# A change to a kernel

A Trainium2 kernel in Tile for eight cores. Each change is traced through the code before it is run; then its result is given, and at the end why.

## The inputs

From the reference program:

~~~python
kernel_name = 'mk_prb_d1_jaxref_r4_2d4126'
~~~

The reference program's inputs, by name, type and shape, before any split over the cores:

~~~text
L0_attn_x: bfloat16 [8, 512, 256]
L0_attn_W_q: bfloat16 [256, 256]
L0_attn_b_q: bfloat16 [256]
L0_attn_W_k: bfloat16 [256, 256]
L0_attn_b_k: bfloat16 [256]
L0_attn_W_v: bfloat16 [256, 256]
L0_attn_b_v: bfloat16 [256]
L0_attn_W_o: bfloat16 [256, 256]
L0_attn_b_o: bfloat16 [256]
L0_attn_rel_k_table: bfloat16 [5, 16]
L0_attn_rel_v_table: bfloat16 [5, 16]
L0_ffn_W_r: bfloat16 [256, 256]
L0_ffn_W_k: bfloat16 [256, 256]
L0_ffn_W_v: bfloat16 [256, 256]
L0_ffn_mu_r: bfloat16 [256]
L0_ffn_mu_k: bfloat16 [256]
~~~

## The kernel

This version passes the check below.

~~~python
import ml_dtypes
import numpy as np
import concourse.replica_groups as rg
from concourse import mybir
from concourse.libnrt import PhysicalAddress
ET = mybir.EngineType
AF = mybir.ActivationFunctionType
ALU = mybir.AluOpType
BF = mybir.dt.bfloat16
F32 = mybir.dt.float32
NCORES = 8
NJ = 4
ORDER = """
warm bn0 mab ag0 mask sq0 bn1 rc0 ag1 xn0 sq1 bcol tbl rc1 tr0 xn1 bn3 tr1 eT0 ag3 ebc eT1 K0 bn2 Q0 eK0 Q1
qA0 vb K1 V0 ag2 eQ1 qB0 rs2 eK1 SC0 qA1 SC1 rvd E0 eV0 misc xn2 wtv xn3 E1 M0 qB1 tr2 emisc qf0 SC2 R eT2 SC3
E2 M1 pdA0 AV0 Q2 pdA1 ewv E3 M2 SC4 eQ2 dgA E4 K2 ma0 qA2 SC5 eK2 wtr peA AV1 E5 V2 qB2 M4 wtk abr0 SC6 abr1
SC7 abk0 E6 abrs pdB0 rr00 eV2 E7 rr01 abk1 pem M5 SC8 mm0 rr10 th0 abks SC9 ma1 E8 rr11 pdB1 M7 md0 kk00 th1
nr0 SC10 nm0 E9 mm1 kk01 ma2 AV4 AV2 E10 ek0 M3 SC11 dgB ma3 E11 AV5 ek20 SC12 M6 AV3 md1 E12 kk10 nr1 M8 SC13
nm1 M9 kk11 peB E13 SC14 ek1 AV8 AV11 mm3 E14 AV10 ek21 SC15 E15 M13 kv0 mm2 SC16 eF0 ot0 E16 AV7 M12 AV6 pz0
AV9 ot1 SC17 M16 SC18 eO1 E17 eO0 md2 pj0 E18 nr2 kv1 M17 yo0 SC19 nm2 X0 pz1 eF1 E19 pj1 AV13 AV14 yo1 AV15
AV17 X1 AV12 md30 AV18 nr30 ot2 AV16 nm30 md31 eO2 AV19 ot30 pz2 nr31 pj2 eO30 pz3 nm31 pj30 yo2 ot31 eO31 X2
pj31 yo3 X3
"""
NC_ = 128 + 8 + 2 + 2
def input_shard_spec():
    return {"L0_attn_x": (("core_a", "core_b", "hbm"), None, None)}
def _consts():
    c = np.zeros((128, NC_), np.float32)
    p = np.arange(128)
    c[p, p] = 1.0
    c[p, 128 + p // 16] = 1.0
    c[:, 136] = (p // 16) % 2 == 0
    c[:, 137] = (p // 16) % 2 == 1
    c[0, 138:140] = -1.0
    c[1, 138] = 1.0
    c[2, 139] = 1.0
    return c.astype(ml_dtypes.bfloat16)
def _addr(arm, rank):
    base = arm.logical - arm.logical % NCORES
    return PhysicalAddress.from_phys(rg.logical_to_physical_core_id(base + rank, trn_type="TRN2"))
def kernel(tc, ins, outs):
    nc = tc.nc
    x, out = ins["L0_attn_x"], outs[0]
    W = {k: ins["L0_attn_W_" + k] for k in "qkvo"}
    B = {k: ins["L0_attn_b_" + k] for k in "qkvo"}
    FW = {k: ins["L0_ffn_W_" + k] for k in "rkv"}
    mu = {k: ins["L0_ffn_mu_" + k] for k in "rk"}
    rk, rv = ins["L0_attn_rel_k_table"], ins["L0_attn_rel_v_table"]
    cdram = nc.inline_tensor(_consts(), name="kconsts")
    V, S, G, T = nc.vector, nc.scalar, nc.gpsimd, nc.tensor
    with (
        tc.sbuf_pool(name="sb", bufs=1) as sb,
        tc.psum_pool(name="pss", bufs=2) as pss,
        tc.psum_pool(name="pso", bufs=1) as pso,
        tc.psum_pool(name="psm", bufs=3) as psm,
        tc.manual_schedule(),
    ):
        def tl(shape, name, dt=BF):
            return sb.tile(shape, dt, name=name)
        def pm(shape, name, dt=F32):
            return psm.tile(shape, dt, name=name, tag="m")
        every = [tl([128, NCORES, 256], f"every{j}") for j in range(NJ)]
        Y = [tl([128, 256], f"y{j}") for j in range(NJ)]
        X = tl([128, 4, 256], "X")
        cst = tl([128, NC_], "cst")
        rows = tl([1, 2, 256], "rows")
        bvb, bo0, rvb = tl([128, 256], "bvb"), tl([128, 256], "bo0"), tl([128, 48], "rvb")
        rkrep = tl([5, 8, 16], "rkrep")
        w = {k: tl([128, 2, 256], "w" + k) for k in "qkvo"}
        fw = {k: tl([128, 2, 256], "fw" + k) for k in "rkv"}
        ident, b8, D = cst[:, 0:128], cst[:, 128:136], cst[0:5, 138:140]
        xv = x[0].rearrange("(j p) c -> p j c", p=128)
        def ld(e, t, src):
            e.dma_start(out=t, in_=src)
        def wsrc(a):
            return a[:, :].rearrange("(a p) d -> p a d", p=128)
        def row(e, i, src):
            ld(e, rows[:, i], src[:].unsqueeze(0))
        ones = tl([128, 512], "ones")
        bqk = tl([128, 2, 2, 128], "bqk")
        V.memset(bqk[:], 0.0)
        G.memset(bo0[:], 0.0)
        S.preload_act_table_set("sqrt_and_others")
        ld(nc.sync, X[:, 0], xv[:, 0])
        ld(nc.scalar, cst[:], cdram[:, :])
        ld(nc.sync, X[:, 1], xv[:, 1])
        ld(nc.sync, w["k"][:], wsrc(W["k"]))
        ld(nc.sync, w["q"][:], wsrc(W["q"]))
        ld(nc.sync, X[:, 2:4], xv[:, 2:4])
        ld(G, bqk[0:1, 1].rearrange("p a b -> p (a b)"), B["k"][:].unsqueeze(0))
        ld(G, bqk[0:1, 0].rearrange("p a b -> p (a b)"), B["q"][:].unsqueeze(0))
        ld(G, bqk[1:2, 1].rearrange("p a (h d) -> p (a h) d", d=16), rk[0:1, :].unsqueeze(1).to_broadcast([1, 16, 16]))
        ld(nc.sync, w["v"][:], wsrc(W["v"]))
        ld(nc.sync, bvb[:], B["v"][:].unsqueeze(0).to_broadcast([128, 256]))
        ld(nc.sync, rvb[:], rv[0:3, :].rearrange("r d -> (r d)").unsqueeze(0).to_broadcast([128, 48]))
        ld(nc.sync, fw["r"][:], wsrc(FW["r"]))
        ld(nc.sync, fw["k"][:], wsrc(FW["k"]))
        row(nc.sync, 0, mu["r"])
        row(nc.sync, 1, mu["k"])
        ld(nc.sync, rkrep[:], rk[:, :].unsqueeze(1).to_broadcast([5, 8, 16]))
        ld(nc.sync, fw["v"][:], wsrc(FW["v"]))
        wov = W["o"][:, :].rearrange("(t g r) d -> t r g d", t=2, g=2)
        for t in range(2):
            ld(nc.sync, w["o"][64 * t : 64 * t + 64], wov[t])
        ld(nc.sync, bo0[0:1], B["o"][:].unsqueeze(0))
        with tc.collective(
            replica_groups=[list(range(NCORES))], shared_outs=[e[:] for e in every], sems=NJ
        ) as cc:
            xnT = tl([128, 2, 514], "xnT")
            KT = tl([128, 2, 514], "KT")
            QAB = tl([128, 2, 2, 512], "QAB")
            VV = tl([128, 4, 2, 16, 17], "VV")
            maskA = tl([128, 2, 256], "maskA")
            eps = tl([128, 1], "eps", F32)
            vb = tl([128, 16, 16], "vb")
            nhalf = tl([128, 2], "nhalf", F32)
            okm = tl([128, 2, 128], "okm", mybir.dt.uint16)
            rvd = tl([128, 2, 17], "rvd")
            OT = tl([128, 4, 2, 128], "OT")
            warm = tl([128, 512], "warm")
            V.memset(warm[:], 0.0)
            V.memset(ones[:], 1.0)
            V.memset(eps[:], 1e-5)
            G.memset(nhalf[:], -0.5)
            G.memset(xnT[:, :, 0:2], 0.0)
            G.memset(KT[:, :, 0:2], 0.0)
            G.memset(VV[:, :, 1, :, 16:17], 1.0)
            G.memset(VV[0:1, 0, 0], 0.0)
            G.memset(rvd[:, :, 16:17], 0.0)
            G.memset(okm[:], 1)
            G.memset(OT[:], 0.0)
            def warmup(n):
                ps = pss.tile([128, 2, 512], F32, name="pswarm", tag="s")
                for i in range(n):
                    T.matmul(ps[:, i % 2], lhsT=warm[:, 0:128], rhs=warm[:], start=True, stop=True, skip_group_check=True)
            st = tl([128, 4, 6], "st", F32)
            mv = tl([128, 4, 2], "mv", F32)
            ve = tl([128, 4], "ve", F32)
            rstd = tl([128, 4], "rstd", F32)
            nmr = tl([128, 4], "nmr", F32)
            xn = tl([128, 4, 256], "xn")
            def stats(j):
                V.bn_stats(st[:, j], X[:, j])
                V.bn_aggr(mv[:, j], st[:, j])
            def rs(j0, n):
                s = slice(j0, j0 + n)
                G.tensor_scalar(ve[:, s], mv[:, s, 1], 1e-5, None, ALU.add)
                G.tensor_tensor(rstd[:, s], ve[:, s], nhalf[:, 0:n], ALU.pow)
            def rs_act(j):
                S.activation(ve[:, j : j + 1], mv[:, j, 1:2], AF.Sqrt, bias=eps[:])
            def xnorm(j):
                V.tensor_scalar(xn[:, j], X[:, j], mv[:, j, 0:1], rstd[:, j : j + 1], ALU.subtract, ALU.mult)
            def xnorm_act(j):
                G.tensor_scalar(nmr[:, j : j + 1], mv[:, j, 0:1], rstd[:, j : j + 1], -1.0, ALU.mult, ALU.mult)
                S.activation(xn[:, j], X[:, j], AF.Identity, bias=nmr[:, j : j + 1], scale=rstd[:, j : j + 1])
            psT_ = {}
            def tr(j0, n):
                ps = psT_[j0] = pm([128, 2, n * 128], "psT", BF)
                for j in range(j0, j0 + n):
                    for c in range(2):
                        T.transpose(
                            ps[:, c, 128 * (j - j0) : 128 * (j - j0) + 128], xn[:, j, 128 * c : 128 * c + 128], ident
                        )
            def eT(j0, n):
                V.tensor_copy(xnT[:, :, 2 + 128 * j0 : 2 + 128 * (j0 + n)], psT_[j0][:])
            mAB = tl([128, 2], "mAB", F32)
            def qk_mm(nm, ps, j0, n):
                bi = "qk".index(nm)
                for t in range(2):
                    if j0 == 0:
                        T.matmul(ps[:, t], lhsT=bqk[:, bi, t], rhs=ones[:, 0 : 128 * n], start=True, stop=False)
                    for c in range(2):
                        T.matmul(
                            ps[:, t], lhsT=w[nm][:, c, 128 * t : 128 * t + 128],
                            rhs=xnT[:, c, 2 + 128 * j0 : 2 + 128 * (j0 + n)], start=(j0 > 0 and c == 0), stop=(c == 1),
                        )
            Qf = tl([128, 2, 512], "Qf")
            bcol = tl([128, 2, 2], "bcol", F32)
            def bcol_pe():
                ps = ps_["bcol"] = pm([128, 2, 2], "psbc")
                for i in range(2):
                    for t in range(2):
                        T.matmul(
                            ps[:, i, t : t + 1], lhsT=bqk[:, i, t], rhs=ones[:, 0:1], start=True, stop=True,
                            skip_group_check=True,
                        )
            def e_bcol():
                V.tensor_copy(bcol[:], ps_["bcol"][:])
            ps_ = {}
            def qk_pe(nm, j0, n):
                if nm == "k" and j0 == 0:
                    ps_["qk0"] = pss.tile([128, 2, 512], F32, name="psqk0", tag="s")
                if j0 == 0:
                    p = ps_["qk0"][:, "kq".index(nm), 0:256].rearrange("p (a b) -> p a b", a=2)
                else:
                    p = pm([128, 2, 128 * n], "ps" + nm)[:]
                ps_[nm, j0] = p
                qk_mm(nm, p, j0, n)
            def ev_k(j0, n):
                s = slice(2 + 128 * j0, 2 + 128 * (j0 + n))
                if j0 == 0:
                    V.tensor_copy(KT[:, :, s], ps_["k", j0])
                else:
                    for t in range(2):
                        V.tensor_scalar(KT[:, t, s], ps_["k", j0][:, t], bcol[:, 1, t : t + 1], None, ALU.add)
            def ev_q(j0, n):
                s = slice(128 * j0, 128 * (j0 + n))
                for t in range(2):
                    V.tensor_scalar(Qf[:, t, s], ps_["q", j0][:, t], bcol[:, 0, t : t + 1], None, ALU.add)
            def q_a(j0, n):
                s = slice(128 * j0, 128 * (j0 + n))
                V.tensor_tensor(QAB[:, 0, :, s], Qf[:, :, s], maskA[:, :, 0 : 128 * n], ALU.mult)
            def q_b(j0, n):
                s = slice(128 * j0, 128 * (j0 + n))
                V.tensor_tensor(QAB[:, 1, :, s], Qf[:, :, s], QAB[:, 0, :, s], ALU.subtract)
            U = [(0, 0, 0), (0, 0, 1)]
            U += [(1, 1, 0), (1, 1, 1), (0, 1, 0), (0, 1, 1)]
            U += [(k, 2, t) for k in (2, 1, 0) for t in range(2)]
            U += [(k, 3, t) for t in range(2) for k in (3, 2, 0, 1)]
            PT = {u: tl([128, 8, 128], f"PT{u[0]}{u[1]}{u[2]}") for u in U}
            pst_ = {}
            def score(u):
                k, j, gp = u
                ps = pss.tile([128, 2, 2, 256], F32, name="pssc", tag="s")
                for t in range(2):
                    for b in range(2):
                        r = 64 * gp + 32 * b
                        T.matmul(
                            ps[:, b, t],
                            lhsT=KT[r : r + 32, t, 2 + 128 * k : 130 + 128 * k],
                            rhs=QAB[r : r + 32, :, t, 128 * j : 128 * j + 128],
                            start=True, stop=True, skip_group_check=True,
                        )
                pst_[u] = ps
            def expu(u):
                k, j, gp = u
                S.activation(
                    PT[u][:].rearrange("p h q -> p (h q)"), pst_[u][:].rearrange("p b t x -> p (b t x)"), AF.Exp, scale=0.25
                )
            def maskp(u):
                k, j, gp = u
                if k == j:
                    G.affine_select(
                        PT[u][:], PT[u][:], [[0, 8], [1, 128]], ALU.is_ge, 0.0, base=-2, channel_multiplier=-1
                    )
                elif k == j - 1:
                    a = PT[u][96:128, :, 0:1]
                    G.affine_select(a, a, [[0, 8], [0, 1]], ALU.is_ge, 0.0, base=30, channel_multiplier=-1)
            po = {}
            def av(u):
                k, j, gp = u
                first = j not in po
                if first:
                    po[j] = pso.tile([128, 272], F32, name="po", tag="o")
                for t in range(2):
                    for b in range(2):
                        for e in range(2):
                            h = 8 * gp + 4 * t + 2 * b + e
                            T.matmul(
                                po[j][:, 17 * h : 17 * h + 17], lhsT=PT[u][:, 4 * b + 2 * t + e],
                                rhs=VV[:, k, 1, h], start=(first and t + b + e == 0), stop=False,
                                skip_group_check=True,
                            )
            def av_md(j, gp=None):
                hs = slice(0, 16) if gp is None else slice(8 * gp, 8 * gp + 8)
                for m in range(2):
                    T.matmul(
                        po[j][:, 17 * hs.start : 17 * hs.stop], lhsT=ident,
                        rhs=md[:, j, m, hs].rearrange("p h d -> p (h d)"),
                        start=False, stop=(m == 1), skip_group_check=True,
                    )
            def hperm(a):
                return a.rearrange("p (t g r) -> p g t r", t=2, g=2)
            def vproj(jp):
                ps = ps_["v", jp] = pm([128, 2, 256], "psv")
                for jj in range(2):
                    j = 2 * jp + jj
                    for c in range(2):
                        T.matmul(
                            ps[:, jj], lhsT=xnT[:, c, 2 + 128 * j : 130 + 128 * j], rhs=hperm(w["v"][:, c]),
                            start=(c == 0), stop=(c == 1),
                        )
            def eV(jp):
                ps = ps_["v", jp]
                V.tensor_tensor(
                    VV[:, 2 * jp : 2 * jp + 2, 1, :, 0:16], ps[:].rearrange("p j (h d) -> p j h d", d=16),
                    vb[:].unsqueeze(1).to_broadcast([128, 2, 16, 16]), ALU.add,
                )
                j0 = 2 * jp
                nc.sync.dma_start(out=VV[1:128, j0 : j0 + 2, 0], in_=VV[0:127, j0 : j0 + 2, 1])
                lo = max(j0, 1)
                nc.sync.dma_start(out=VV[0:1, lo : j0 + 2, 0], in_=VV[127:128, lo - 1 : j0 + 1, 1])
            rd = tl([128, 6], "rd", F32)
            R = tl([128, 2, 8], "R")
            def misc_b():
                ps = ps_["misc"] = pm([128, 8], "psmisc")
                T.matmul(ps[:, 0:2], lhsT=rkrep[:].rearrange("r h d -> r (h d)"), rhs=D, start=True, stop=True)
                for wi in range(2):
                    for c in range(2):
                        T.matmul(
                            ps[:, 2 + 2 * wi + c : 3 + 2 * wi + c], lhsT=rows[:, wi, 128 * c : 128 * c + 128],
                            rhs=ones[0:1, 0:1], start=True, stop=True,
                        )
            def e_misc():
                V.tensor_copy(rd[:], ps_["misc"][:, 0:6])
            def mk_R():
                for m in range(2):
                    V.tensor_scalar(R[:, m], b8, rd[:, m : m + 1], None, ALU.mult)
            pd = tl([128, 2, 2, 512], "pd")
            pe = tl([128, 4, 2, 16], "pe")
            md = tl([128, 4, 2, 16, 17], "md")
            def pdm(hf, m):
                s = slice(256 * hf, 256 * hf + 256)
                V.tensor_tensor(
                    pd[:, m, :, s], Qf[:, :, s], KT[:, :, 1 + m + 256 * hf : 257 + m + 256 * hf], ALU.mult
                )
            def diag_pe(hf):
                ps = pm([128, 2, 2, 16], "pst")
                for jj in range(2):
                    j = 2 * hf + jj
                    s = slice(128 * j, 128 * j + 128)
                    for m in range(2):
                        for t in range(2):
                            o = ps[:, jj, m].rearrange("p (g t r) -> p g t r", g=2, t=2)[:, :, t]
                            T.matmul(o, lhsT=pd[:, m, t, s], rhs=b8, start=True, stop=False, skip_group_check=True)
                            T.matmul(o, lhsT=Qf[:, t, s], rhs=R[:, m], start=False, stop=True, skip_group_check=True)
                ps_["pst", hf] = ps
            def pexp(hf):
                S.activation(pe[:, 2 * hf : 2 * hf + 2], ps_["pst", hf][:], AF.Exp, scale=0.25)
            def md_add(j):
                V.tensor_tensor(md[:, j], VV[:, j], rvd[:].unsqueeze(2).to_broadcast([128, 2, 16, 17]), ALU.add)
            def md_mul(j):
                G.tensor_tensor(md[:, j], md[:, j], pe[:, j].unsqueeze(3).to_broadcast([128, 2, 16, 17]), ALU.mult)
            rl = tl([128, 4, 16], "rl", F32)
            On = tl([128, 4, 16, 16], "On")
            def pov(j):
                return po[j][:].rearrange("p (h d) -> p h d", d=17)
            def nrec(j, hs):
                V.reciprocal(rl[:, j, hs], pov(j)[:, hs, 16])
            def nmul(j, hs):
                V.tensor_tensor(
                    On[:, j, hs], pov(j)[:, hs, 0:16],
                    rl[:, j, hs].unsqueeze(2).to_broadcast([128, hs.stop - hs.start, 16]), ALU.mult,
                )
            def ot(j, cs):
                ps = ps_["ot", j, cs[0]] = pm([128, len(cs), 128], "pot", BF)
                for i, c in enumerate(cs):
                    T.transpose(ps[:, i], On[:, j, 8 * c : 8 * c + 8, :].rearrange("p h d -> p (h d)"), ident)
            def eO(j, cs):
                n = len(cs)
                V.copy_predicated(OT[:, j, cs[0] : cs[0] + n], okm[:, 0:n], ps_["ot", j, cs[0]][:])
            py = {}
            def proj0(j):
                py[j] = pm([128, 256], "py")
                T.matmul(py[j][:], lhsT=ones[:, 0:128], rhs=bo0[:], start=True, stop=False)
                T.matmul(py[j][:], lhsT=ident, rhs=X[:, j], start=False, stop=False)
            def proj(j, cs):
                for c in cs:
                    T.matmul(py[j][:], lhsT=OT[:, j, c], rhs=w["o"][:, c], start=False, stop=(c == 1))
            def yout(j):
                V.tensor_tensor(Y[j][:], py[j][:], F[:, j], ALU.add)
            ov = out[:, :, :].rearrange("b (j p) c -> j p b c", p=128)
            def exchange(j):
                for arm in tc.SwitchCoreId(engines=[ET.Pool, ET.SP], n=128):
                    rank = arm.logical % NCORES
                    root = _addr(arm, 0)
                    if rank != 0:
                        mask = rg.get_dma_mask_from_physical(arm.pa.phys, root.phys)
                        cc.remote_dma(
                            every[j][:, rank, :], Y[j][:], remote_sem=cc.sems[j],
                            pid=root.pnc, routing_id=root.rid, dma_engine_mask=mask,
                        )
                    else:
                        if j == 0:
                            cc.wait_entry_barrier(synchronizes=[])
                        n = 0
                        for r in range(1, NCORES):
                            src = _addr(arm, r)
                            n += bin(rg.get_dma_mask_from_physical(src.phys, arm.pa.phys)).count("1")
                        nc.sync.dma_start(out=ov[j][:, 0], in_=Y[j][:])
                        cc.wait_inc(cc.sems[j], n, acquire=[every[j][:]])
                        nc.sync.dma_start(out=ov[j][:, 1:8], in_=every[j][:, 1:8])
            AB = tl([128, 2, 2, 2, 256], "AB")
            wvT = tl([128, 2, 256], "wvT")
            th = tl([128, 4, 256], "th")
            ka = tl([128, 2, 512], "ka")
            kr = tl([128, 2, 512], "kr")
            F = tl([128, 4, 256], "F")
            def wtr(nm):
                ps = ps_["w", nm] = pm([128, 2, 256], "pswt", BF)
                for a in range(2):
                    for c in range(2):
                        T.transpose(ps[:, c, 128 * a : 128 * a + 128], fw[nm][:, a, 128 * c : 128 * c + 128], ident)
            def e_wv():
                V.tensor_scalar(wvT[:], ps_["w", "v"][:], 0.5, None, ALU.mult)
            def abm(nm, c):
                wi = "rk".index(nm)
                V.tensor_scalar(
                    AB[:, wi, 0, c], ps_["w", nm][:, c], rd[:, 2 + 2 * wi + c : 3 + 2 * wi + c], None, ALU.mult
                )
            def abs_(nm):
                wi = "rk".index(nm)
                V.tensor_tensor(AB[:, wi, 1], ps_["w", nm][:], AB[:, wi, 0], ALU.subtract)
            CP = [(0, 0), (1, 0), (0, 1), (1, 1)]
            def ffn_r(jp, jj):
                if jj == 0:
                    ps_["r", jp] = pm([128, 2, 256], "psr")
                ps = ps_["r", jp]
                if True:
                    j = 2 * jp + jj
                    for i, (c, pv) in enumerate(CP):
                        T.matmul(
                            ps[:, jj], lhsT=xnT[:, c, 2 - pv + 128 * j : 130 - pv + 128 * j], rhs=AB[:, 0, pv, c],
                            start=(i == 0), stop=(i == 3),
                        )
            def th_(jp):
                S.activation(th[:, 2 * jp : 2 * jp + 2], ps_["r", jp][:], AF.Tanh, scale=0.5)
            def ffn_k(dch, hf):
                if hf == 0:
                    ps_["kk", dch] = pm([128, 512], "psk")
                ps = ps_["kk", dch]
                for i, (c, pv) in enumerate(CP[2 * hf : 2 * hf + 2], 2 * hf):
                    T.matmul(
                        ps[:], lhsT=AB[:, 1, pv, c, 128 * dch : 128 * dch + 128], rhs=xnT[:, c, 2 - pv : 514 - pv],
                        start=(i == 0), stop=(i == 3),
                    )
            def e_k(dch):
                V.tensor_scalar(kr[:, dch], ps_["kk", dch][:], 0.0, None, ALU.max)
            def e_k2(dch):
                V.tensor_tensor(ka[:, dch], kr[:, dch], kr[:, dch], ALU.mult)
            def ffn_v(jp):
                ps = ps_["kv", jp] = pm([128, 2, 256], "pskv")
                for jj in range(2):
                    j = 2 * jp + jj
                    for dch in range(2):
                        T.matmul(
                            ps[:, jj], lhsT=ka[:, dch, 128 * j : 128 * j + 128], rhs=wvT[:, dch],
                            start=(dch == 0), stop=(dch == 1),
                        )
            def eF(jp):
                V.scalar_tensor_tensor(
                    F[:, 2 * jp : 2 * jp + 2], th[:, 2 * jp : 2 * jp + 2], 1.0, ps_["kv", jp][:], ALU.add, ALU.mult
                )
            def vbias():
                for t in range(2):
                    V.tensor_tensor(
                        vb[:].rearrange("p (g t r) d -> p g t r d", g=2, t=2)[:, :, t],
                        bvb[:].rearrange("p (t g r d) -> p t g r d", t=2, g=2, d=16)[:, t],
                        rvb[:, 0:16].unsqueeze(1).unsqueeze(1).to_broadcast([128, 2, 4, 16]), ALU.add,
                    )
            def rvdiff():
                V.tensor_tensor(
                    rvd[:, :, 0:16], rvb[:, 16:48].rearrange("p (m d) -> p m d", m=2),
                    rvb[:, 0:16].unsqueeze(1).to_broadcast([128, 2, 16]), ALU.subtract,
                )
            def qf0():
                V.tensor_tensor(Qf[:, :, 0:128], QAB[:, 0, :, 0:128], QAB[:, 1, :, 0:128], ALU.add)
            allh = slice(0, 16)
            hh = (slice(0, 8), slice(8, 16))
            def sb(e, i):
                def f():
                    S.activation(QAB[:, e, :, 0:128], ps_["q", 0], AF.Copy, scale=mAB[:, e : e + 1])
                return f
            ops = {
                "warm": lambda: warmup(7),
                "mab": lambda: V.tensor_copy(mAB[:], cst[:, 136:138]),
                "tbl": lambda: S.preload_act_table_set("exp_and_others"),
                "mask": lambda: V.tensor_scalar(
                    maskA[:], ones[:].rearrange("p (a b) -> p a b", a=2), mAB[:, 0:1], None, ALU.mult
                ),
                "bcol": bcol_pe, "ebc": e_bcol, "rs2": lambda: rs(2, 2),
                "vb": vbias, "rvd": rvdiff, "misc": misc_b, "emisc": e_misc, "R": mk_R, "qf0": qf0,
                "dgA": lambda: diag_pe(0), "dgB": lambda: diag_pe(1), "peA": lambda: pexp(0), "peB": lambda: pexp(1),
                "pem": lambda: G.memset(pe[0:1, 0, 0], 0.0),
                "wtr": lambda: wtr("r"), "wtk": lambda: wtr("k"), "wtv": lambda: wtr("v"), "ewv": e_wv,
                "abrs": lambda: abs_("r"), "abks": lambda: abs_("k"),
                "qA0": sb(0, 0), "qB0": sb(1, 0),
                "qA1": lambda: q_a(1, 1), "qB1": lambda: q_b(1, 1), "qA2": lambda: q_a(2, 2), "qB2": lambda: q_b(2, 2),
            }
            def add(name, fn, *a):
                ops[name] = lambda: fn(*a)
            for j in range(4):
                add(f"bn{j}", V.bn_stats, st[:, j], X[:, j])
                add(f"ag{j}", V.bn_aggr, mv[:, j], st[:, j])
                add(f"xn{j}", xnorm, j)
                add(f"ma{j}", md_add, j)
                add(f"mm{j}", md_mul, j)
                add(f"pz{j}", proj0, j)
                add(f"yo{j}", yout, j)
                add(f"X{j}", exchange, j)
            for j in range(3):
                add(f"md{j}", av_md, j)
                add(f"nr{j}", nrec, j, allh)
                add(f"nm{j}", nmul, j, allh)
                add(f"ot{j}", ot, j, [0, 1])
                add(f"eO{j}", eO, j, [0, 1])
                add(f"pj{j}", proj, j, [0, 1])
            for g in range(2):
                add(f"md3{g}", av_md, 3, g)
                add(f"nr3{g}", nrec, 3, hh[g])
                add(f"nm3{g}", nmul, 3, hh[g])
                add(f"ot3{g}", ot, 3, [g])
                add(f"eO3{g}", eO, 3, [g])
                add(f"pj3{g}", proj, 3, [g])
                add(f"sq{g}", rs_act, g)
                add(f"rc{g}", V.reciprocal, rstd[:, g : g + 1], ve[:, g : g + 1])
                add(f"abr{g}", abm, "r", g)
                add(f"abk{g}", abm, "k", g)
                add(f"V{2 * g}", vproj, g)
                add(f"eV{2 * g}", eV, g)
                add(f"pdA{g}", pdm, 0, g)
                add(f"pdB{g}", pdm, 1, g)
                for h in range(2):
                    add(f"kk{g}{h}", ffn_k, g, h)
                    add(f"rr{g}{h}", ffn_r, g, h)
                add(f"ek{g}", e_k, g)
                add(f"ek2{g}", e_k2, g)
                add(f"th{g}", th_, g)
                add(f"kv{g}", ffn_v, g)
                add(f"eF{g}", eF, g)
            for i, (j, n) in enumerate([(0, 1), (1, 1), (2, 2)]):
                add(f"tr{i}", tr, j, n)
                add(f"eT{i}", eT, j, n)
                for c in "kq":
                    add(f"{c.upper()}{i}", qk_pe, c, j, n)
                add(f"eK{i}", ev_k, j, n)
                add(f"eQ{i}", ev_q, j, n)
            for i, u in enumerate(U):
                add(f"SC{i}", score, u)
                add(f"E{i}", expu, u)
                add(f"M{i}", maskp, u)
                add(f"AV{i}", av, u)
            for name in ORDER.split():
                ops[name]()
~~~

## The check

Each version is built for the chip and then run in the instruction-level simulator with its race detector on. The run must end, and the outputs must be finite and agree with the reference within bounds. A version can fail by a data race, a semaphore race, a deadlock, NaN or inf, wrong values, a read of memory that it has not written, or a refusal by the build. The simulator fills memory that was never written with NaN and refuses most reads of bytes that still belong to an earlier tile. Tile gives a tile its slot at its first write; tiles of one tag take their slots in the order in which the code first writes them, while other ready work may be reordered; a deadlock over slots is found when the kernel is built.

## Change 1, to the kernel above

~~~diff
--- before.py
+++ after.py
@@ -1,3 +1,4 @@
+import math
 import ml_dtypes
 import numpy as np
 import concourse.replica_groups as rg
@@ -10,16 +11,17 @@
 F32 = mybir.dt.float32
 NCORES = 8
 NJ = 4
+LIMIT = 41472.0
 ORDER = """
-warm bn0 mab ag0 mask sq0 bn1 rc0 ag1 xn0 sq1 bcol tbl rc1 tr0 xn1 bn3 tr1 eT0 ag3 ebc eT1 K0 bn2 Q0 eK0 Q1
-qA0 vb K1 V0 ag2 eQ1 qB0 rs2 eK1 SC0 qA1 SC1 rvd E0 eV0 misc xn2 wtv xn3 E1 M0 qB1 tr2 emisc qf0 SC2 R eT2 SC3
-E2 M1 pdA0 AV0 Q2 pdA1 ewv E3 M2 SC4 eQ2 dgA E4 K2 ma0 qA2 SC5 eK2 wtr peA AV1 E5 V2 qB2 M4 wtk abr0 SC6 abr1
-SC7 abk0 E6 abrs pdB0 rr00 eV2 E7 rr01 abk1 pem M5 SC8 mm0 rr10 th0 abks SC9 ma1 E8 rr11 pdB1 M7 md0 kk00 th1
-nr0 SC10 nm0 E9 mm1 kk01 ma2 AV4 AV2 E10 ek0 M3 SC11 dgB ma3 E11 AV5 ek20 SC12 M6 AV3 md1 E12 kk10 nr1 M8 SC13
-nm1 M9 kk11 peB E13 SC14 ek1 AV8 AV11 mm3 E14 AV10 ek21 SC15 E15 M13 kv0 mm2 SC16 eF0 ot0 E16 AV7 M12 AV6 pz0
-AV9 ot1 SC17 M16 SC18 eO1 E17 eO0 md2 pj0 E18 nr2 kv1 M17 yo0 SC19 nm2 X0 pz1 eF1 E19 pj1 AV13 AV14 yo1 AV15
-AV17 X1 AV12 md30 AV18 nr30 ot2 AV16 nm30 md31 eO2 AV19 ot30 pz2 nr31 pj2 eO30 pz3 nm31 pj30 yo2 ot31 eO31 X2
-pj31 yo3 X3
+warm bn0 mab ag0 sq0 bn1 rc0 ag1 xn0 sq1 tbl tr0 rc1 xn1 eT0 tr1 bn2 mask KB1 bn3 K0 xb0 eT1 Q0 ag3 ag2 eK0 K1
+rs2 qA0 QB1 Q1 eK1 qB0 D0 eQ1 D1 SC0 vb qA1 V0 xn3 E0 qB1 xb1 SC1 xn2 misc eV0 tr2 qf0 E1 SC2 emisc eT2 R QB2
+pdA1 KB2 M0 E2 Q2 gR pdA0 SC3 eQ2 wtr M1 E3 SC4 abr0 K2 sQ1 dgA abr1 E4 rvd xb2 eK2 SC5 AV0 M3 abrs AV1 E5 wtk
+pdB1 rr00 qA2 rr01 sk1 peA abk0 qB2 rr10 abk1 th0 rr11 pdB0 M5 abks pem SC6 sk0 th1 sQ0 SC7 ma0 E6 kk00 ma1
+xb3 kk01 E7 dgB mm1 ek0 SC8 V2 peB E8 M7 SC9 eV2 gmm E9 SC10 M4 gr1 M8 kk10 mm0 E10 kk11 SC11 ek1 M9 wtv M6
+E11 md0 ewv SC12 nr0 gtr kv1 nm0 E12 M2 ma2 SC13 eF1 AV4 AV3 E13 mm2 SC14 ma3 ot0 gr2 AV5 AV2 E14 md1 mm3 ifV
+kv0 nr1 SC15 eO0 pz0 M12 SC16 nm1 E15 eF0 pj0 AV8 AV11 E16 AV7 M13 yo0 AV6 SC17 X0 ot1 AV9 E17 M16 AV10 eO1
+md2 SC18 nr2 pz1 pj1 nm2 M17 E18 SC19 yo1 ot2 pz2 AV13 X1 eO2 E19 AV12 AV18 pj2 AV14 AV15 yo2 md30 AV17 X2
+md31 nr30 AV19 nm30 AV16 nr31 nm31 ot30 pz3 eO30 ot31 eO31 pj30 pj31 yo3 X3
 """
 NC_ = 128 + 8 + 2 + 2
 def input_shard_spec():
@@ -64,7 +66,7 @@
         X = tl([128, 4, 256], "X")
         cst = tl([128, NC_], "cst")
         rows = tl([1, 2, 256], "rows")
-        bvb, bo0, rvb = tl([128, 256], "bvb"), tl([128, 256], "bo0"), tl([128, 48], "rvb")
+        bvb, bob, rvb = tl([128, 256], "bvb"), tl([128, 256], "bob"), tl([128, 48], "rvb")
         rkrep = tl([5, 8, 16], "rkrep")
         w = {k: tl([128, 2, 256], "w" + k) for k in "qkvo"}
         fw = {k: tl([128, 2, 256], "fw" + k) for k in "rkv"}
@@ -79,7 +81,6 @@
         ones = tl([128, 512], "ones")
         bqk = tl([128, 2, 2, 128], "bqk")
         V.memset(bqk[:], 0.0)
-        G.memset(bo0[:], 0.0)
         S.preload_act_table_set("sqrt_and_others")
         ld(nc.sync, X[:, 0], xv[:, 0])
         ld(nc.scalar, cst[:], cdram[:, :])
@@ -93,6 +94,7 @@
         ld(nc.sync, w["v"][:], wsrc(W["v"]))
         ld(nc.sync, bvb[:], B["v"][:].unsqueeze(0).to_broadcast([128, 256]))
         ld(nc.sync, rvb[:], rv[0:3, :].rearrange("r d -> (r d)").unsqueeze(0).to_broadcast([128, 48]))
+        ld(nc.sync, bob[:], B["o"][:].unsqueeze(0).to_broadcast([128, 256]))
         ld(nc.sync, fw["r"][:], wsrc(FW["r"]))
         ld(nc.sync, fw["k"][:], wsrc(FW["k"]))
         row(nc.sync, 0, mu["r"])
@@ -102,7 +104,6 @@
         wov = W["o"][:, :].rearrange("(t g r) d -> t r g d", t=2, g=2)
         for t in range(2):
             ld(nc.sync, w["o"][64 * t : 64 * t + 64], wov[t])
-        ld(nc.sync, bo0[0:1], B["o"][:].unsqueeze(0))
         with tc.collective(
             replica_groups=[list(range(NCORES))], shared_outs=[e[:] for e in every], sems=NJ
         ) as cc:
@@ -164,49 +165,41 @@
             def eT(j0, n):
                 V.tensor_copy(xnT[:, :, 2 + 128 * j0 : 2 + 128 * (j0 + n)], psT_[j0][:])
             mAB = tl([128, 2], "mAB", F32)
-            def qk_mm(nm, ps, j0, n):
-                bi = "qk".index(nm)
+            def qk_bias(nm, j0, n):
+                qk_tile(nm, j0, n)
                 for t in range(2):
-                    if j0 == 0:
-                        T.matmul(ps[:, t], lhsT=bqk[:, bi, t], rhs=ones[:, 0 : 128 * n], start=True, stop=False)
+                    T.matmul(
+                        ps_[nm, j0][:, t], lhsT=bqk[:, "qk".index(nm), t], rhs=ones[:, 0 : 128 * n],
+                        start=(t == 0), stop=False, skip_group_check=True,
+                    )
+            def qk_mm(nm, j0, n):
+                ps = ps_[nm, j0]
+                for t in range(2):
                     for c in range(2):
                         T.matmul(
                             ps[:, t], lhsT=w[nm][:, c, 128 * t : 128 * t + 128],
-                            rhs=xnT[:, c, 2 + 128 * j0 : 2 + 128 * (j0 + n)], start=(j0 > 0 and c == 0), stop=(c == 1),
+                            rhs=xnT[:, c, 2 + 128 * j0 : 2 + 128 * (j0 + n)],
+                            start=False, stop=(c == 1), skip_group_check=True,
                         )
             Qf = tl([128, 2, 512], "Qf")
-            bcol = tl([128, 2, 2], "bcol", F32)
-            def bcol_pe():
-                ps = ps_["bcol"] = pm([128, 2, 2], "psbc")
-                for i in range(2):
-                    for t in range(2):
-                        T.matmul(
-                            ps[:, i, t : t + 1], lhsT=bqk[:, i, t], rhs=ones[:, 0:1], start=True, stop=True,
-                            skip_group_check=True,
-                        )
-            def e_bcol():
-                V.tensor_copy(bcol[:], ps_["bcol"][:])
             ps_ = {}
+            def qk_tile(nm, j0, n):
+                if j0 == 0:
+                    if "qk0" not in ps_:
+                        ps_["qk0"] = pss.tile([128, 2, 512], F32, name="psqk0", tag="s")
+                    ps_[nm, j0] = ps_["qk0"][:, "kq".index(nm), 0:256].rearrange("p (a b) -> p a b", a=2)
+                else:
+                    ps_[nm, j0] = pm([128, 2, 128 * n], "ps" + nm)[:]
             def qk_pe(nm, j0, n):
-                if nm == "k" and j0 == 0:
-                    ps_["qk0"] = pss.tile([128, 2, 512], F32, name="psqk0", tag="s")
                 if j0 == 0:
-                    p = ps_["qk0"][:, "kq".index(nm), 0:256].rearrange("p (a b) -> p a b", a=2)
-                else:
-                    p = pm([128, 2, 128 * n], "ps" + nm)[:]
-                ps_[nm, j0] = p
-                qk_mm(nm, p, j0, n)
+                    qk_bias(nm, j0, n)
+                qk_mm(nm, j0, n)
             def ev_k(j0, n):
                 s = slice(2 + 128 * j0, 2 + 128 * (j0 + n))
-                if j0 == 0:
-                    V.tensor_copy(KT[:, :, s], ps_["k", j0])
-                else:
-                    for t in range(2):
-                        V.tensor_scalar(KT[:, t, s], ps_["k", j0][:, t], bcol[:, 1, t : t + 1], None, ALU.add)
+                V.tensor_copy(KT[:, :, s], ps_["k", j0])
             def ev_q(j0, n):
                 s = slice(128 * j0, 128 * (j0 + n))
-                for t in range(2):
-                    V.tensor_scalar(Qf[:, t, s], ps_["q", j0][:, t], bcol[:, 0, t : t + 1], None, ALU.add)
+                V.tensor_copy(Qf[:, :, s], ps_["q", j0])
             def q_a(j0, n):
                 s = slice(128 * j0, 128 * (j0 + n))
                 V.tensor_tensor(QAB[:, 0, :, s], Qf[:, :, s], maskA[:, :, 0 : 128 * n], ALU.mult)
@@ -305,7 +298,7 @@
                 V.tensor_copy(rd[:], ps_["misc"][:, 0:6])
             def mk_R():
                 for m in range(2):
-                    V.tensor_scalar(R[:, m], b8, rd[:, m : m + 1], None, ALU.mult)
+                    G.tensor_scalar(R[:, m], b8, rd[:, m : m + 1], None, ALU.mult)
             pd = tl([128, 2, 2, 512], "pd")
             pe = tl([128, 4, 2, 16], "pe")
             md = tl([128, 4, 2, 16, 17], "md")
@@ -314,17 +307,20 @@
                 V.tensor_tensor(
                     pd[:, m, :, s], Qf[:, :, s], KT[:, :, 1 + m + 256 * hf : 257 + m + 256 * hf], ALU.mult
                 )
+            def diag_j(ps, j, first=True):
+                s = slice(128 * j, 128 * j + 128)
+                for t in range(2):
+                    o = ps.rearrange("p m (g t r) -> p t m g r", g=2, t=2)[:, t]
+                    T.matmul(
+                        o, lhsT=Qf[:, t, s], rhs=R[:].rearrange("p m (g r) -> p m g r", g=2), start=(first and t == 0), stop=False,
+                        skip_group_check=True,
+                    )
+                    for m in range(2):
+                        T.matmul(o[:, m], lhsT=pd[:, m, t, s], rhs=b8, start=False, stop=True, skip_group_check=True)
             def diag_pe(hf):
-                ps = pm([128, 2, 2, 16], "pst")
+                ps = ps_["pst", hf] = pm([128, 2, 2, 16], "pst")
                 for jj in range(2):
-                    j = 2 * hf + jj
-                    s = slice(128 * j, 128 * j + 128)
-                    for m in range(2):
-                        for t in range(2):
-                            o = ps[:, jj, m].rearrange("p (g t r) -> p g t r", g=2, t=2)[:, :, t]
-                            T.matmul(o, lhsT=pd[:, m, t, s], rhs=b8, start=True, stop=False, skip_group_check=True)
-                            T.matmul(o, lhsT=Qf[:, t, s], rhs=R[:, m], start=False, stop=True, skip_group_check=True)
-                ps_["pst", hf] = ps
+                    diag_j(ps[:, jj], 2 * hf + jj, jj == 0)
             def pexp(hf):
                 S.activation(pe[:, 2 * hf : 2 * hf + 2], ps_["pst", hf][:], AF.Exp, scale=0.25)
             def md_add(j):
@@ -350,10 +346,12 @@
                 n = len(cs)
                 V.copy_predicated(OT[:, j, cs[0] : cs[0] + n], okm[:, 0:n], ps_["ot", j, cs[0]][:])
             py = {}
+            xb = tl([128, 4, 256], "xb")
+            def xbias(j):
+                G.tensor_tensor(xb[:, j], X[:, j], bob[:], ALU.add)
             def proj0(j):
                 py[j] = pm([128, 256], "py")
-                T.matmul(py[j][:], lhsT=ones[:, 0:128], rhs=bo0[:], start=True, stop=False)
-                T.matmul(py[j][:], lhsT=ident, rhs=X[:, j], start=False, stop=False)
+                T.matmul(py[j][:], lhsT=ident, rhs=xb[:, j], start=True, stop=False)
             def proj(j, cs):
                 for c in cs:
                     T.matmul(py[j][:], lhsT=OT[:, j, c], rhs=w["o"][:, c], start=False, stop=(c == 1))
@@ -425,8 +423,8 @@
                         start=(i == 0), stop=(i == 3),
                     )
             def e_k(dch):
-                V.tensor_scalar(kr[:, dch], ps_["kk", dch][:], 0.0, None, ALU.max)
-            def e_k2(dch):
+                ps = ps_["kk", dch][:]
+                V.tensor_scalar(kr[:, dch], ps, 0.0, None, ALU.max)
                 V.tensor_tensor(ka[:, dch], kr[:, dch], kr[:, dch], ALU.mult)
             def ffn_v(jp):
                 ps = ps_["kv", jp] = pm([128, 2, 256], "pskv")
@@ -443,21 +441,122 @@
                 )
             def vbias():
                 for t in range(2):
-                    V.tensor_tensor(
+                    G.tensor_tensor(
                         vb[:].rearrange("p (g t r) d -> p g t r d", g=2, t=2)[:, :, t],
                         bvb[:].rearrange("p (t g r d) -> p t g r d", t=2, g=2, d=16)[:, t],
                         rvb[:, 0:16].unsqueeze(1).unsqueeze(1).to_broadcast([128, 2, 4, 16]), ALU.add,
                     )
             def rvdiff():
-                V.tensor_tensor(
+                G.tensor_tensor(
                     rvd[:, :, 0:16], rvb[:, 16:48].rearrange("p (m d) -> p m d", m=2),
                     rvb[:, 0:16].unsqueeze(1).to_broadcast([128, 2, 16]), ALU.subtract,
                 )
             def qf0():
-                V.tensor_tensor(Qf[:, :, 0:128], QAB[:, 0, :, 0:128], QAB[:, 1, :, 0:128], ALU.add)
+                G.tensor_tensor(Qf[:, :, 0:128], QAB[:, 0, :, 0:128], QAB[:, 1, :, 0:128], ALU.add)
+            sqk = tl([128, 2, 2, 512], "sqk")
+            R2 = tl([128, 16], "R2")
+            red = tl([128, 3], "red")
+            m3 = tl([1, 3], "m3", F32)
+            bound = tl([1, 1], "bound", F32)
+            safe = tl([1, 1], "safe", mybir.dt.int32)
+            def sq_k(t):
+                G.tensor_tensor(sqk[:, 1, t], KT[:, t, 2:514], KT[:, t, 2:514], ALU.mult)
+            def sq_q(t):
+                V.tensor_tensor(sqk[:, 0, t], Qf[:, t], Qf[:, t], ALU.mult)
+            def g_rel():
+                r = R[:].rearrange("p m h -> p (m h)")
+                V.tensor_tensor(R2[:], r, r, ALU.mult)
+            def g_norms():
+                ps = ps_["gn"] = pm([128, 3, 4, 16], "psgn")
+                T.matmul(
+                    ps[:, 2], lhsT=ones[:, 0:128], rhs=R2[:].unsqueeze(1).to_broadcast([128, 4, 16]),
+                    start=True, stop=True, skip_group_check=True,
+                )
+                for i in range(2):
+                    for t in range(2):
+                        for j in range(4):
+                            T.matmul(
+                                ps[:, i, j, 8 * t : 8 * t + 8], lhsT=sqk[:, i, t, 128 * j : 128 * j + 128], rhs=b8,
+                                start=False, stop=True, skip_group_check=True,
+                            )
+            def g_max():
+                V.tensor_reduce(red[:], ps_["gn"][:].rearrange("p a j h -> p a (j h)"), mybir.AxisListType.X, ALU.max)
+            scr_ = {}
+            def g_tr():
+                scr_["t"] = pm([128, 512], "psgt")
+                ps = ps_["gt"] = scr_["t"][0:1, 0:384].rearrange("p (a k) -> p a k", a=3)
+                for i in range(3):
+                    T.matmul(
+                        ps[:, i], lhsT=red[:, i : i + 1], rhs=ident, start=(i == 0), stop=True, skip_group_check=True
+                    )
+            def g_flag():
+                V.tensor_reduce(m3[:], ps_["gt"], mybir.AxisListType.X, ALU.max)
+                V.scalar_tensor_tensor(bound[:], m3[:, 1:2], m3[:, 2:3], m3[:, 0:1], ALU.add, ALU.mult)
+                V.tensor_scalar(safe[:], bound[:], LIMIT, None, ALU.is_le)
+            def slow_path():
+                dsc, Z, ebase = tl([128, 2, 16], "dsc", F32), tl([128, 514], "Z", F32), tl([128, 514], "ebase", F32)
+                mx, ls, P = tl([128, 1], "mx", F32), tl([128, 1], "ls", F32), tl([128, 512], "Pslow")
+                PTs, dv, o1, o2 = tl([128, 4, 128], "PTs"), tl([128, 2, 16], "dv", F32), tl([128, 16], "o1", F32), tl([128, 16, 16], "o2")
+                G.memset(ebase[:], math.e)
+                scr = scr_["t"]
+                for j in range(4):
+                    n = 128 * (j + 1)
+                    ps = scr[:, 0:32].rearrange("p (m h) -> p m h", m=2)
+                    diag_j(ps, j)
+                    V.tensor_copy(dsc[:], ps)
+                    if j == 0:
+                        V.memset(dsc[0:1, 0], -1e30)
+                    for h in range(16):
+                        g, t, b, e = h // 8, h // 4 % 2, h // 2 % 2, h % 2
+                        r = 64 * g + 32 * b
+                        T.matmul(
+                            scr[:, 0:n], lhsT=QAB[r : r + 32, e, t, 128 * j : 128 * j + 128],
+                            rhs=KT[r : r + 32, t, 2 : 2 + n], start=True, stop=True, skip_group_check=True,
+                        )
+                        V.tensor_scalar(Z[:, 0:n], scr[:, 0:n], 0.25, None, ALU.mult)
+                        G.affine_select(
+                            Z[:, 0:n], Z[:, 0:n], [[-1, n]], ALU.is_ge, -1e30, base=128 * j - 2, channel_multiplier=1
+                        )
+                        V.tensor_scalar(Z[:, n : n + 2], dsc[:, :, h], 0.25, None, ALU.mult)
+                        z = Z[:, 0 : n + 2]
+                        V.tensor_reduce(mx[:], z, mybir.AxisListType.X, ALU.max)
+                        V.tensor_scalar(z, z, mx[:], None, ALU.subtract)
+                        G.tensor_tensor(z, ebase[:, 0 : n + 2], z, ALU.pow)
+                        V.tensor_reduce(ls[:], z, mybir.AxisListType.X, ALU.add)
+                        V.reciprocal(ls[:], ls[:])
+                        V.tensor_scalar(z, z, ls[:], None, ALU.mult)
+                        V.tensor_copy(P[:, 0:n], Z[:, 0:n])
+                        for k in range(j + 1):
+                            s = slice(128 * k, 128 * k + 128)
+                            T.matmul(scr[:, s], lhsT=P[:, s], rhs=ident, start=(k == 0), stop=True, skip_group_check=True)
+                        V.tensor_copy(PTs[:, 0 : j + 1].rearrange("p k q -> p (k q)"), scr[:, 0:n])
+                        pa = scr[:, 0:16]
+                        for k in range(j + 1):
+                            T.matmul(pa, lhsT=PTs[:, k], rhs=VV[:, k, 1, h, 0:16], start=(k == 0), stop=(k == j))
+                        V.tensor_tensor(dv[:], VV[:, j, :, h, 0:16], rvd[:, :, 0:16], ALU.add)
+                        V.scalar_tensor_tensor(o1[:], dv[:, 0], Z[:, n : n + 1], pa, ALU.mult, ALU.add)
+                        V.scalar_tensor_tensor(o2[:, h], dv[:, 1], Z[:, n + 1 : n + 2], o1[:], ALU.mult, ALU.add)
+                    for c in range(2):
+                        T.matmul(
+                            scr[:, 128 * c : 128 * c + 128], lhsT=o2[:, 8 * c : 8 * c + 8].rearrange("p h d -> p (h d)"),
+                            rhs=ident, start=(c == 0), stop=True, skip_group_check=True,
+                        )
+                    V.tensor_copy(OT[:, j].rearrange("p c q -> p (c q)"), scr[:, 0:256])
+                G.memset(okm[:], 0)
+            def guard():
+                r = nc.values_load(
+                    safe[:], engines=(ET.DVE, ET.PE, ET.Pool), min_val=0, max_val=1,
+                    skip_runtime_bounds_check_because="a comparison writes it: 0 or 1",
+                )
+                with tc.If(r != 1, preferred_fallthrough_block=False, name="slow"):
+                    slow_path()
+            def dummy(n):
+                ps = pm([128, 512], "psdum")
+                for i in range(n):
+                    T.matmul(ps[:], lhsT=warm[:, 0:128], rhs=warm[:], start=True, stop=True, skip_group_check=True)
             allh = slice(0, 16)
             hh = (slice(0, 8), slice(8, 16))
-            def sb(e, i):
+            def qmask0(e):
                 def f():
                     S.activation(QAB[:, e, :, 0:128], ps_["q", 0], AF.Copy, scale=mAB[:, e : e + 1])
                 return f
@@ -465,16 +564,16 @@
                 "warm": lambda: warmup(7),
                 "mab": lambda: V.tensor_copy(mAB[:], cst[:, 136:138]),
                 "tbl": lambda: S.preload_act_table_set("exp_and_others"),
-                "mask": lambda: V.tensor_scalar(
+                "mask": lambda: G.tensor_scalar(
                     maskA[:], ones[:].rearrange("p (a b) -> p a b", a=2), mAB[:, 0:1], None, ALU.mult
                 ),
-                "bcol": bcol_pe, "ebc": e_bcol, "rs2": lambda: rs(2, 2),
+                "rs2": lambda: rs(2, 2),
                 "vb": vbias, "rvd": rvdiff, "misc": misc_b, "emisc": e_misc, "R": mk_R, "qf0": qf0,
                 "dgA": lambda: diag_pe(0), "dgB": lambda: diag_pe(1), "peA": lambda: pexp(0), "peB": lambda: pexp(1),
                 "pem": lambda: G.memset(pe[0:1, 0, 0], 0.0),
                 "wtr": lambda: wtr("r"), "wtk": lambda: wtr("k"), "wtv": lambda: wtr("v"), "ewv": e_wv,
                 "abrs": lambda: abs_("r"), "abks": lambda: abs_("k"),
-                "qA0": sb(0, 0), "qB0": sb(1, 0),
+                "qA0": qmask0(0), "qB0": qmask0(1),
                 "qA1": lambda: q_a(1, 1), "qB1": lambda: q_b(1, 1), "qA2": lambda: q_a(2, 2), "qB2": lambda: q_b(2, 2),
             }
             def add(name, fn, *a):
@@ -486,6 +585,7 @@
                 add(f"ma{j}", md_add, j)
                 add(f"mm{j}", md_mul, j)
                 add(f"pz{j}", proj0, j)
+                add(f"xb{j}", xbias, j)
                 add(f"yo{j}", yout, j)
                 add(f"X{j}", exchange, j)
             for j in range(3):
@@ -514,7 +614,6 @@
                     add(f"kk{g}{h}", ffn_k, g, h)
                     add(f"rr{g}{h}", ffn_r, g, h)
                 add(f"ek{g}", e_k, g)
-                add(f"ek2{g}", e_k2, g)
                 add(f"th{g}", th_, g)
                 add(f"kv{g}", ffn_v, g)
                 add(f"eF{g}", eF, g)
@@ -523,6 +622,9 @@
                 add(f"eT{i}", eT, j, n)
                 for c in "kq":
                     add(f"{c.upper()}{i}", qk_pe, c, j, n)
+                if j:
+                    for c in "kq":
+                        add(f"{c.upper()}B{i}", qk_bias, c, j, n)
                 add(f"eK{i}", ev_k, j, n)
                 add(f"eQ{i}", ev_q, j, n)
             for i, u in enumerate(U):
@@ -530,5 +632,11 @@
                 add(f"E{i}", expu, u)
                 add(f"M{i}", maskp, u)
                 add(f"AV{i}", av, u)
+            for t in range(2):
+                add(f"sk{t}", sq_k, t)
+                add(f"sQ{t}", sq_q, t)
+            ops.update(gR=g_rel, gmm=g_norms, gr1=g_max, gtr=g_tr, gr2=g_flag, ifV=guard)
+            for i in range(10):
+                add(f"D{i}", dummy, 1)
             for name in ORDER.split():
                 ops[name]()
~~~

### Trace

1. The diff in order.
 - `math`, `LIMIT`, and a new `ORDER`.
 - `bo0` becomes `bob`, a [128,256] broadcast load; the memset and row load of `bo0` go.
 - `qk_mm` splits into `qk_bias`, `qk_tile` and `qk_mm`; `bcol` goes; `ev_k` and `ev_q` become plain copies.
 - `mk_R`, `vbias`, `rvdiff`, `qf0` and `mask` move to GpSimd.
 - `diag_j` uses one `start` per bank.
 - `xbias` feeds `proj0`; `e_k2` folds into `e_k`.
 - New guard chain (`sq_k`, `sq_q`, `g_*`), `slow_path` under `tc.If`, and dummies in tag `m`.
 - `sb(e, i)` is renamed `qmask0`.

2. `qk_bias`: `start=(t == 0)`, while t=1 has `start=False`. Does t=1 add onto stale PSUM? The `k` view at j0=0 is bank 0 of `qk0`, the `q` view bank 1; the `pm` tile for j0=1 is 1 KiB and for j0=2 is 2 KiB, each inside one bank. The Trainium skill's PSUM page says a first matmul clears the bits over the whole bank in the quadrants written, and a later one without the flag overwrites where the bit is clear. So t=0 clears and writes its columns, t=1 overwrites its own, and the c=0,1 matmuls then add to both. `K1` comes after `KB1`, `Q1` after `QB1`, `Q2` after `QB2`, `K2` after `KB2`; at j0=0 `qk_pe` calls the bias itself. The bias now covers what `bcol` added: `bqk` row 0 holds the bias, and row 1 of the k half holds `rk[0]`, against `ones`.

3. `diag_j`: `o` is [128, m2, g2, r4] with steps 16, 8, 1, and `rhs` is `R` as [128,2,2,4]; 16 elements each. For jj=0, t=0 the start clears the bank; t=1 and jj=1 find clear bits in other columns and overwrite. The `pd` matmuls then add into `o[:, m]`, 8 elements from `b8`. Head index 8g+4t+r matches block 4g+r. Each sum is the old one in another order.

4. Tag `m`, 3 slots, counted as if taken in turn: tr0:0, tr1:1, KB1:2, QB1:0 (eT0 precedes), D0:1 (eT1), D1:2 (eK1), V0:0 (eQ1), misc:1, tr2:2, QB2:0 (eV0), KB2:1 (emisc), wtr:2 (eT2), dgA:0 (eQ2), wtk:1 (eK2), rr00:2 (abr0, abr1, abrs), rr10:0 (peA), kk00:1 (abk0, abk1, abks), dgB:2 (th0), V2:0 (th1), gmm:1 (ek0), kk10:2 (peB), wtv:0 (eV2), gtr:1 (gr1), kv1:2 (ek1), ot0:0 (ewv), kv0:1 (ifV, last user of `psgt`), pz0:2 (eF1), ot1:0 (eO0), pz1:1 (eF0), ot2:2 (yo0), pz2:0 (eO1), ot30:1 (yo1), pz3:2 (eO2), ot31:0 (yo2). Every releasing reader stands earlier in `ORDER`, so no cycle appears.

5. Tag `s`: `SC0` follows `warm` and `SC1` follows `qk0`, whose readers `eK0`, `qA0`, `qB0` are earlier. SC2 follows E0, SC10 follows E8, SC19 follows E17. Tag `o`: AV4 (j=1) comes after nm0, AV8 (j=2) after nm1, AV13 (j=3) after nm2. md31 precedes AV19 and AV16, but those only add, and nr31 is after both.

6. Can a moved reader outrun its writer? `mask` follows `mab`. `R` follows `emisc`. `vb` precedes `eV0`, and `rvd` precedes `ma0`. `sQ1` follows `qf0`, `eQ1`, `eQ2`; `sk1` follows `eK2`. `pdA1` stands before `eQ2`, but reads Qf columns 0:256 only, and KT up to 258, filled by eK0 and eK1. `pdB1` stands after eQ2 and eK2. `kv1` has ek0, ek1 and ewv ahead. `pem` lies between peA and mm0. xb0..xb3 each precede their `pz`. M2 precedes AV2, M17 precedes AV17, M16 precedes AV16. All writers come first.

7. Is any operand of a moved GpSimd operation in PSUM, which that engine cannot reach? `rd`, `b8`, `ones`, `mAB`, `bvb`, `rvb`, `QAB`, `KT`, `X`, `bob` are all SBUF tiles; `emisc` and the `ev_*` copies, which read PSUM, remain on Vector.

8. Guard chain. `g_norms` writes ps[:,2] first with start, 64 columns, then 16 matmuls of 8 columns without it fill i=0,1 for j=0..3, t=0,1: 128 columns, all on clear bits. `g_max` reads 192 written columns. `red` is bf16, but the reduction is a max, so no low-precision sum arises. `g_tr` puts three [1,128] rows in one bank, start on the first only; `g_flag` reads exactly those. `bound` is (k+rel)·q in fp32; `safe` is an int32 0 or 1.

9. Slow path names. Earlier, `def sb` rebound the pool name that `tl` closes over, so a late `tl` would call a function. `slow_path` calls `tl` late; the rename to `qmask0` leaves `sb` the pool. Its new tiles add roughly 8 KiB a partition; the printed tiles are far below the limit.

10. Slow path operands. Z is 514 wide, with n+2 ≤ 514. GpSimd touches Z, `ebase` and `okm` only. The one instruction mixing spaces, `o1`, has a single PSUM tensor `pa`. Row-tile matmuls at r = 0, 32, 64, 96 into one bank are separated by the Vector read of `scr`, which Tile orders. `scr` is `psgt`, still live because its slot goes only after `ifV`.

11. Does the block harm the fast result? `OT` is written inside the branch, and `okm` zeroed only there; eO0, the first `copy_predicated`, is after `ifV`, so with the branch untaken `okm` is 1 everywhere and `OT` gets the fast values. With it taken, `okm` 0 keeps the slow ones: causal limit i ≤ q−2 plus the two diagonals matches `base=-2`, and the row-0 term is −1e30 as `pem` makes it 0. ScalarE and SP issue nothing inside. The arguments of `values_load` and `tc.If` rest on builder code not printed.

12. `xb` rounds X + b_o to bf16 before the product with `ident`, a small error beside the bf16 `Y`. `e_k` keeps the same two operations on `kr`.

13. No fault follows from the printed lines. The riskiest new access is the `psgt` bank held across other `m` tiles into the conditional; it closes because only kv1 and ot0 take slots meanwhile, each with its reader earlier, and `kv0` follows `ifV`. The residual risk is a build refusal around the conditional. A pass is the forecast.

Verdict before the run: it passes the check (chance of passing: 82 in 100).

### Result

The version passed the check.

## Why change 1 passed

A near version deadlocked:

~~~text
concourse.bass_interp.DeadlockException: Deadlock detected!
Tile psd_671 (needed by I-659, BassTileConditionalBlock from kernel.py::547) is waiting for a slot of tag 'm' of pool 'psm' (bufs=3); only 1 of that tag's slots is held (by pot_628), but this control-flow block can't start until as many are free as its body uses.
If the tiles on a line above must be live at the same time, raise bufs= for their tag or give some of them another tag.
Core 0, ins I-2322, InstMatmult from kernel.py::434 deadlocked waiting for instruction I-659, BassTileConditionalBlock from kernel.py::547 to start in instruction I-2322
[cut]
~~~

From that version to this one (the hunks that bear on the fault; 2 others are left out):

~~~diff
--- before.py
+++ after.py
@@ -482,6 +482,8 @@
             def g_max():
                 V.tensor_reduce(red[:], ps_["gn"][:].rearrange("p a j h -> p a (j h)"), mybir.AxisListType.X, ALU.max)
+            scr_ = {}
             def g_tr():
-                ps = ps_["gt"] = pm([1, 3, 128], "psgt")
+                scr_["t"] = pm([128, 512], "psgt")
+                ps = ps_["gt"] = scr_["t"][0:1, 0:384].rearrange("p (a k) -> p a k", a=3)
                 for i in range(3):
                     T.matmul(
@@ -497,9 +499,10 @@
                 PTs, dv, o1, o2 = tl([128, 4, 128], "PTs"), tl([128, 2, 16], "dv", F32), tl([128, 16], "o1", F32), tl([128, 16, 16], "o2")
                 G.memset(ebase[:], math.e)
+                scr = scr_["t"]
                 for j in range(4):
                     n = 128 * (j + 1)
-                    ps = pm([128, 2, 16], "psd")
-                    diag_j(ps[:], j)
-                    V.tensor_copy(dsc[:], ps[:])
+                    ps = scr[:, 0:32].rearrange("p (m h) -> p m h", m=2)
+                    diag_j(ps, j)
+                    V.tensor_copy(dsc[:], ps)
                     if j == 0:
                         V.memset(dsc[0:1, 0], -1e30)
@@ -525,18 +527,20 @@
                         V.tensor_scalar(z, z, ls[:], None, ALU.mult)
                         V.tensor_copy(P[:, 0:n], Z[:, 0:n])
-                        pt = pm([128, j + 1, 128], "psp", BF)
                         for k in range(j + 1):
-                            T.transpose(pt[:, k], P[:, 128 * k : 128 * k + 128], ident)
-                        V.tensor_copy(PTs[:, 0 : j + 1], pt[:])
-                        pa = pm([128, 16], "psa")
+                            s = slice(128 * k, 128 * k + 128)
+                            T.matmul(scr[:, s], lhsT=P[:, s], rhs=ident, start=(k == 0), stop=True, skip_group_check=True)
+                        V.tensor_copy(PTs[:, 0 : j + 1].rearrange("p k q -> p (k q)"), scr[:, 0:n])
+                        pa = scr[:, 0:16]
                         for k in range(j + 1):
-                            T.matmul(pa[:], lhsT=PTs[:, k], rhs=VV[:, k, 1, h, 0:16], start=(k == 0), stop=(k == j))
+                            T.matmul(pa, lhsT=PTs[:, k], rhs=VV[:, k, 1, h, 0:16], start=(k == 0), stop=(k == j))
                         V.tensor_tensor(dv[:], VV[:, j, :, h, 0:16], rvd[:, :, 0:16], ALU.add)
-                        V.scalar_tensor_tensor(o1[:], dv[:, 0], Z[:, n : n + 1], pa[:], ALU.mult, ALU.add)
+                        V.scalar_tensor_tensor(o1[:], dv[:, 0], Z[:, n : n + 1], pa, ALU.mult, ALU.add)
                         V.scalar_tensor_tensor(o2[:, h], dv[:, 1], Z[:, n + 1 : n + 2], o1[:], ALU.mult, ALU.add)
-                    pt = pm([128, 2, 128], "pso2", BF)
                     for c in range(2):
-                        T.transpose(pt[:, c], o2[:, 8 * c : 8 * c + 8].rearrange("p h d -> p (h d)"), ident)
-                    V.tensor_copy(OT[:, j], pt[:])
+                        T.matmul(
+                            scr[:, 128 * c : 128 * c + 128], lhsT=o2[:, 8 * c : 8 * c + 8].rearrange("p h d -> p (h d)"),
+                            rhs=ident, start=(c == 0), stop=True, skip_group_check=True,
+                        )
+                    V.tensor_copy(OT[:, j].rearrange("p c q -> p (c q)"), scr[:, 0:256])
                 G.memset(okm[:], 0)
             def guard():
~~~

The place most likely to break is the conditional in `guard()`. In `ORDER`, `ot0` writes a tag `m` tile before `ifV`; its only reader, `eO0`, stands after `ifV`, and needs the `OT` and `okm` that the block may write. So one of the three slots cannot come free before the block.

The near version's `slow_path` allocated `psd`, `psp`, `psa` and `pso2` in that tag. Its message gives the deciding rule: the block "can't start until as many are free as its body uses". The only slot held was `pot_628`, the tile of `ot0`. Two of the three slots were free and that was too few, so the body needed all three. The block waited for `eO0`'s release, and `eO0` comes after the block.

The passing version makes one full-bank tile before the block, `scr_["t"] = pm([128, 512], "psgt")`, and the body only takes views: `scr = scr_["t"]`, `pa = scr[:, 0:16]`. The block asks for no `m` slot, so `ot0` may stay held. `psgt` stays live through `ifV`. With `kv1` read by `eF1` before `ifV`, three slots suffice: `psgt`, `kv1`, `ot0`.

On a chip. No chip run of this version is shown, and a pass in the simulator leaves that open.

The trace in hindsight. The forecast was right. Step 4 decided it, counting tag `m` and naming `ifV` the last user of `psgt`, with step 10 on `scr`. Step 13 says of `kv1` and `ot0` "each with its reader earlier". That holds for the readers that free the slots they take, `ek1` and `ewv`, and for `kv1`'s own reader `eF1`, but not for `ot0`'s own reader `eO0`, which follows `ifV`. Step 9's "roughly 8 KiB" is a little high: the printed shapes sum to about 7 KiB, and nothing turns on it. The gap: no step says that the body allocates no `m` tile, or that a conditional must find its body's slots free while `ot0` waits for `eO0`; that is the near version's fault. Step 11 left `values_load` and `tc.If` to unprinted builder code; the pass settles that they build. Whether the inputs ever took the slow branch is not shown, so its arithmetic in steps 10 and 11 counts as not run.

To carry over. When a conditional block is added to a Tile kernel, list the pool slots its body allocates and the tiles written before it but read only after it; by the message, the block starts only when enough slots of the tag are free.
